# A change to a kernel

A Trainium2 kernel in raw Bass. Each change is traced through the code before it is run; then its result is given, and at the end why.

## The inputs

From the reference program:

~~~python
kernel_name = 'mk_xattn_ffn_d1_seqx_r4_3b9cda'
~~~

The reference program's inputs, by name, type and shape:

~~~text
x: float32 [8, 256, 512]
ctx_2048: float32 [8, 256, 512]
mask_Bx1x2048_fk1: float32 [8, 1, 512]
L0_xattn_Wq: float32 [256, 256]
L0_xattn_bq: float32 [256]
L0_xattn_Wk: float32 [256, 256]
L0_xattn_bk: float32 [256]
L0_xattn_Wv: float32 [256, 256]
L0_xattn_bv: float32 [256]
L0_ffn_router_w: float32 [8, 512]
L0_ffn_shared_gate: float32 [352, 512]
L0_ffn_shared_up: float32 [352, 512]
L0_ffn_shared_down: float32 [512, 352]
L0_ffn_w_gate: float32 [8, 352, 512]
L0_ffn_w_up: float32 [8, 352, 512]
L0_ffn_w_down: float32 [8, 512, 352]
~~~

## The kernel

This version passes the check below. Parts that the changes do not touch are left out, as marked.

~~~python
import concourse.bass as bass
from concourse import mybir
from contextlib import ExitStack
F32 = mybir.dt.float32
BF = mybir.dt.bfloat16
HF = mybir.dt.float16
U32 = mybir.dt.uint32
I32 = mybir.dt.int32
ALU = mybir.AluOpType
ACT = mybir.ActivationFunctionType
AX = mybir.AxisListType
B = 8
T = 512
NU = 16
NG = 32
NE = 8
NTILE = 39
# ... lines 18 to 26 stand in the diff
    def __init__(self):
        self.items = []
    def at(self, when, emit):
        self.items.append((when, len(self.items), emit))
    def run(self, eng):
        for _, _, emit in sorted(self.items, key=lambda x: x[:2]):
            emit(eng)
class Chain:
    def __init__(self, sem):
        self.sem, self.n = sem, 0
    def step(self, eng, ins):
        ins.then_inc(self.sem, 1)
# ... lines 39 to 48 stand in the diff
    stack = ExitStack()
    with stack:
        def sb(name, shape, dt):
            return stack.enter_context(nc.sbuf_tensor(name, shape, dt))
        def sem(name):
            return stack.enter_context(nc.semaphore(name))
        X = sb("X", [128, 16, T], F32)
        ident = sb("ident", [128, 128], F32)
        identb = sb("identb", [128, 128], BF)
        SW = sb("SW", [128, 4384], F32)
        sgw = SW[:, 0:1440].rearrange("p (k i) -> p k i", k=4)
        suw = SW[:, 1440:2848].rearrange("p (k i) -> p k i", k=4)
        sdw = SW[:, 2848:4384].rearrange("p (k i) -> p k i", k=3)
        YB0 = sb("YB0", [128, 8, T], BF)
        BIG = sb("BIG", [128, 8, 4352], BF)
        big = BIG[:, :, :].rearrange("p e n -> p (e n)")
# ... lines 65 to 70 stand in the diff
        E = sb("E", [128, 4, 4, T], F32)
        CT = sb("CT", [128, 2, 2, T], F32)
        XN = sb("XN", [128, 2, 2, T], F32)
        WP = sb("WP", [128, 3072], F32)
        WQ = WP[:, 0:1536].rearrange("p (a b c) -> p a b c", a=3, b=2)
        PT = WP[:, 1536:2560].bitcast(HF).rearrange("p (a b c) -> p a b c", a=2, b=2)
        ML = sb("ML", [128, 2, 4, T], F32)
        MB, U, A = ML[:, 0, 0:2, :], ML[:, 0, 2:4, :], ML[:, 1, 0:2, :]
        RB, T1 = ML[:, 1, 2, :], ML[:, 1, 3, :]
        bvB = sb("bvB", [128, 256], F32)
        bqkc = sb("bqkc", [128, 4], F32)
# ... lines 82 to 90 stand in the diff
        NT = sb("NT", [8, 2, T], HF)
        SM = sb("SM", [128, 32], F32)
        RC = sb("RC", [128, 32], F32)
        ST6 = sb("ST6", [128, 4, 6], F32)
        MV = sb("MV", [128, 4, 2], F32)
        VE = sb("VE", [128, 4], F32)
        R0 = sb("R0", [128, 4], F32)
        RT = sb("RT", [128, 4], F32)
        RR = sb("RR", [128, 2, 4], F32)
        NMR = sb("NMR", [128, 2, 4], F32)
        iotai = sb("iotai", [128, NTILE], I32)
# ... lines 102 to 106 left out
        PS = stack.enter_context(nc.psum_tensor("PS", [128, 8, T], F32))
        AVB = 7
        ef = E[:, :, :, :].rearrange("p a b c -> p (a b c)")
# ... lines 110 to 114 left out
        Y = [CT[:, :, :, :].rearrange("p a b n -> p (a b) n"), XN[:, :, :, :].rearrange("p a b n -> p (a b) n")]
# ... lines 116 to 120 left out
        at = [2944]
# ... lines 122 to 130 left out
        LG = table([T], rows=8)
# ... lines 132 to 146 left out
        XT = [cf[:, 2048 + 1024 * i:3072 + 1024 * i].rearrange("p (k n) -> p k n", k=4) for i in range(2)]
        YS = [xf[:, 1024 * i:1024 * i + 1024].rearrange("p (a n) -> p a n", a=2) for i in range(2)]
        HT = [xf[:, 2048 + 768 * i:2816 + 768 * i].rearrange("p (k n) -> p k n", k=3) for i in range(2)]
        HE = E[:, 2, 0, 0:384].bitcast(BF).rearrange("p (a n) -> p a n", a=2)
        GB = E[:, 0, 0:4, :].rearrange("p a t -> p (a t)").bitcast(BF).rearrange("p (a t) -> p a t", a=8)
        def qb(u):
            return (u % 3 - 1) % 3
        s = {n: sem(n) for n in (
# ... lines 155 to 163 stand in the diff
        s_pw = [sem(f"pw{i}") for i in range(2)]
        s_ld = [sem(f"ld{i}") for i in range(3)]
        s_nl = [sem(f"nl{i}") for i in range(2)]
        s_u = [sem(f"u{i}") for i in range(2)]
        s_ys = [sem(f"ys{i}") for i in range(2)]
        s_xs = [sem(f"xs{i}") for i in range(2)]
        s_g = [sem(f"gth{i}") for i in range(8)]
        pe, act, dve, pool, sp = (Queue() for _ in range(5))
        dch, pch = Chain(s["dch"]), Chain(s["pch"])
        ring, mring = [], []
        for g in range(NG):
            for st in range(4):
                for jj in range(2):
                    ring.append((g / 2 + (st + .5 * jj) * IT, ("x", g, st, jj)))
                    for a in range(2):
# ... lines 179 to 187 stand in the diff
        yi = {name: i for i, (_, name) in enumerate(mring)}
        when_at = {name: t for t, name in ring + mring}
        NRING, NMX = len(ring), len(mring)
        def slot(name):
            return 3 + 2 * (zi[name] % 2)
        def take_slot(e, name):
            if zi[name] >= 2:
                e.wait_ge(s["rc"], zi[name] - 1)
        def take_bank(e, name):
            if yi[name] >= 3:
                e.wait_ge(s["mc"], yi[name] - 2)
# ... lines 199 to 222 left out
            def f(e):
                if i == 0:
                    e.wait_ge(s["fz"], 1)
                e.dma_start(xs[256 * i:256 * i + 256].rearrange("(a p) t -> p a t", p=128), YB0[:, 0:2, :])\
                    .then_inc(s["fill"], 16)
# ... lines 228 to 230 left out
        def load_tm(e):
            m8 = mask.rearrange("b (c t) -> b c t", t=32)
            for b in range(B):
                e.dma_start(TM[:, b, :], m8[b:b + 1].broadcast_to([8, 16, 32])).then_inc(s["tm"], 16)
        sp.at(0.3, load_tm)
        for b in range(2, B):
            sp.at(2 * b - 6 + .02, load_x(b))
# ... lines 238 to 241 left out
        sp.at(10.02, load_shared)
        sp.at(-20, sp_setup)
        def load_expert(i):
            def emit(e):
                e.dma_start(BIG[:, i, :], we[i]).then_inc(s["we"], 16)
# ... lines 247 to 255 stand in the diff
            e.affine_select(out=identh, in_=identh, compare_op=ALU.not_equal, fill=1.0, base=0,
                            pattern=[[-1, 128]], channel_multiplier=1).then_inc(s["id"], 1)
            e.memset(ident[:, :], 0.0).then_inc(s["id"], 1)
            e.wait_ge(s["id"], 3)
            e.affine_select(out=ident[:, :], in_=ident[:, :], compare_op=ALU.not_equal, fill=1.0, base=0,
                            pattern=[[-1, 128]], channel_multiplier=1).then_inc(s["id"], 1)
            e.memset(identb[:, :], 0.0).then_inc(s["id"], 1)
            e.wait_ge(s["id"], 5)
            e.affine_select(out=identb[:, :], in_=identb[:, :], compare_op=ALU.not_equal, fill=1.0, base=0,
                            pattern=[[-1, 128]], channel_multiplier=1).then_inc(s["id"], 1)
            e.iota(iotai[:, :], [[1, NTILE]], base=0, channel_multiplier=0).then_inc(s["id"], 1)
            e.wait_ge(s["id"], 7)
            e.tensor_copy(iotaf[:, :], iotai[:, :]).then_inc(s["id"], 1)
            e.wait_ge(s["id"], 8)
            e.tensor_scalar(rev8[:, :], iotaf[:, 0:8], -1.0, 8.0, ALU.mult, ALU.add).then_inc(s["id"], 1)
# ... lines 271 to 273 left out
        def aux_store(e):
            e.wait_ge(s["ax"], 1)
            def q_row(r, p, k):
                e.dma_start(auxq[:, r, :].rearrange("b (c t) -> b c t", t=32), ZP[:, p, k, :]).then_inc(s["axw"], 16)
            def k_row(r, p):
                e.dma_start(auxk[:, r, :].rearrange("b (c t) -> b c t", t=32), ZP[:, p, 2, :]).then_inc(s["axw"], 16)
# ... lines 280 to 284 left out
            k_row(2, 0)
            k_row(3, 0)
            k_row(4, 1)
            e.dma_start(auxk[:, 0:2, :].rearrange("b r t -> b (r t)"), ef[0:8, 0:512].bitcast(HF))\
                .then_inc(s["axw"], 16)
# ... lines 290 to 295 stand in the diff
            e.wait_ge(s["msk"], 16)
            e.tensor_scalar(Z[:, 0, :], MK[:, :], -1.0, 32000.0, ALU.add, ALU.mult)
            e.tensor_scalar(Z[:, 1, :], MK[:, :], 32000.0, None, ALU.mult)
            dch.step(e, e.tensor_scalar(Z[:, 2, :], MK[:, :], -1.0, 32000.0, ALU.add, ALU.mult))
            dch.step(e, e.tensor_copy(ZP[:, 0, :, :], Z[:, :, :]))
            e.tensor_tensor(ZP[:, 1, :, :], Z[:, :, :], ZP[:, 0, :, :], ALU.subtract).then_inc(s["ax"], 1)
        dve.at(-10.8, dve_aux)
        def norm(n, tA, tP, tB, tN):
            k = 2 if n < 8 else 4
            x0 = 2 * n if n < 8 else 4 * (n - 8)
            def stage_a(e):
# ... lines 307 to 314 left out
                for i in range(k):
                    ins = e.bn_aggr(MV[:, i, :], ST6[:, i, :])
# ... lines 317 to 334 left out
            def normalise(e):
# ... lines 336 to 340 left out
                else:
                    if n >= 10:
                        e.wait_ge(s["gu"], tuse[n - 10] + 1)
                        e.wait_ge(s["ba"], n - 9)
                        e.wait_ge(s["yb"], n - 9)
                    elif n == 8:
                        e.wait_ge(s["mp"], yi["v", 15, 1] + 1)
                        e.wait_ge(s["rp"], zi["k", 15, 1] + 1)
                    else:
                        e.wait_ge(s["rp"], zi["q", 15, 1] + 1)
                    dst = Y[n % 2]
                for i in range(k):
                    ins = e.activation(dst[:, i, :], X[:, x0 + i, :], ACT.Identity,
                                       bias=NMR[:, n % 2, i:i + 1], scale=RR[:, n % 2, i:i + 1])
                ins.then_inc(s["xn"], 1)
            dve.at(tA, stage_a)
            pool.at(tP, stage_p)
# ... lines 358 to 363 stand in the diff
                name = ("qk"[i], w, h)
                cols = slice(256 * h, 256 * h + 256)
                def mm(e):
                    take_slot(e, name)
                    if h == 0:
                        if i == 0:
                            e.wait_ge(s["xn"], b + 1)
                        else:
                            e.wait_ge(s_ct[b % 2], 16 * (b // 2 + 1))
                        if w == 0:
                            e.wait_ge(s["w1"], 16) if i else e.wait_ge(s["w"], 32)
                    for kt in range(2):
                        src = XN[:, b % 2, kt, cols] if i == 0 else CT[:, b % 2, kt, cols]
                        ins = e.matmul(PS[:, slot(name), 0:256], WQ[:, i, kt, 128 * o:128 * o + 128], src,
                                       start=(kt == 0), stop=(kt == 1))
# ... lines 379 to 456 stand in the diff
                e.wait_ge(s_pw[0], 48 * (w + 1))
# ... lines 458 to 475 stand in the diff
                name = ("v", w, j)
                st = 2 * half + j
                bank = yi[name] % 3
                def mm(e):
                    take_bank(e, name)
                    if j == 0:
                        e.wait_ge(s_ct[b % 2], 16 * (b // 2 + 1))
                        if w == 0:
                            e.wait_ge(s["w2"], 16)
                    for kt in range(2):
                        ins = e.matmul(PS[:, bank, 0:256], CT[:, b % 2, kt, 128 * st:128 * st + 128],
                                       WQ[:, 2, kt, :], start=(kt == 0), stop=(kt == 1))
                    ins.then_inc(s["mp"], 1)
# ... lines 489 to 498 left out
                def scale(e):
# ... lines 500 to 506 left out
        def load_ctx(b):
            def emit(e):
                e.wait_ge(s["mp"], yi["v", 2 * b - 3, 1] + 1)
                e.wait_ge(s["rp"], zi["k", 2 * b - 3, 1] + 1)
# ... lines 511 to 514 left out
            sp.at(when_at["v", 2 * b - 3, 1] + .4 * IT, emit)
        def scores_max(g):
            u, j0 = g // 2, 2 * (g % 2)
            for tt in range(4):
                for jj in range(2):
                    for a in range(2):
                        name = ("s", g, tt, jj, a)
# ... lines 522 to 528 stand in the diff
                        def mx(e, tt=tt, jj=jj, a=a, name=name):
                            e.wait_ge(s["mp"], yi[name] + 1)
                            c = 4 * tt + 2 * a + jj
                            e.tensor_reduce(MX[:, g % 2, c:c + 1], PS[:, yi[name] % 3, :], AX.X, ALU.max)\
                                .then_inc(s["mc"], 1)
                        pe.at(when_at[name], mm)
                        dve.at(when_at[name] + DA, mx)
            last = ("s", g, 3, 1, 1)
            def split(e):
                e.wait_ge(s["mc"], yi[last] + 1)
                if g >= 2:
                    e.wait_ge(s["rp"], zi["n", g - 2] + 1)
                top = MX[:, g % 2, :].rearrange("p (t a j) -> p t a j", t=4, a=2)
                p = NMP[:, g % 2, :, :].rearrange("p t (a q j) -> p t a q j", a=2, q=2)
                dch.step(e, e.tensor_scalar(p[:, :, :, 0, :], top, -1 / 32768, None, ALU.mult))
                e.scalar_tensor_tensor(p[:, :, :, 1, :], top, -1 / 32768, p[:, :, :, 0, :], ALU.mult, ALU.subtract)\
                    .then_inc(s["nm"], 1)
# ... lines 546 to 548 left out
            def turn(e):
                take_slot(e, name)
                e.wait_ge(s["nm"], g + 1)
                if g == 0:
                    e.wait_ge(s["id"], 2)
                for tt in range(4):
                    ins = e.transpose(turned[:, 128 * tt:128 * tt + 128], NMP[:, g % 2, tt, :], identh)
                ins.then_inc(s["rp"], 1)
            pe.at(when_at[name], turn)
            def evac(e):
                e.wait_ge(s["rp"], zi[name] + 1)
                if g >= 2:
                    e.wait_ge(s_nl[g % 2], 32 * (g // 2))
                e.activation(NT[:, g % 2, :], turned[:, 0:T], ACT.Copy).then_inc(s["rc"], 1)
# ... lines 563 to 569 stand in the diff
            sp.at(when_at[name] + .3 * IT, place)
        def attend(g):
            u, j0, b = g // 2, 2 * (g % 2), g // 4
            t0 = g / 2
            for st in range(4):
                for jj in range(2):
                    name = ("x", g, st, jj)
                    def mm(e, st=st, jj=jj, name=name):
                        if st == 0 and jj == 0:
                            e.wait_ge(s_nl[g % 2], 32 * (g // 2 + 1))
                        take_slot(e, name)
                        for a in range(2):
                            rows = slice(64 * a, 64 * a + NK)
                            ins = e.matmul(PS[:, slot(name) + a, :],
                                           QK[rows, qb(u), 1, j0 + jj, 128 * st:128 * st + 128],
                                           QK[rows, qb(u), 0, j0 + jj, :], start=True, stop=True)
                        ins.then_inc(s["rp"], 1)
                    pe.at(when_at[name], mm)
                    def ex(e, st=st, jj=jj, name=name):
# ... lines 589 to 594 left out
                        e.activation(E[:, st, 2 * jj:2 * jj + 2, :], PS[:, slot(name):slot(name) + 2, :], ACT.Exp,
                                     scale=1 / 1024).then_inc(s["rc"], 1)
                    act.at(when_at[name] + DA, ex)
                def av(e, st=st):
                    e.wait_ge(s["rc"], zi["x", g, st, 1] + 1)
# ... lines 600 to 606 left out
                    for hh in range(4):
                        ins = e.matmul(PS[32 * hh:32 * hh + 32, AVB, :],
                                       VT[:, b % 2, st, 4 * (g % 4) + hh, :], E[:, st, hh, :],
                                       start=(st == 0), stop=(st == 3))
                    ins.then_inc(s["av"], 1)
                pe.at(t0 + (st + 1.25) * IT, av)
# ... lines 613 to 642 stand in the diff
                    e.wait_ge(s["rw"], 16 * u)
                if u == 0:
                    e.wait_ge(s["tm"], 16 * B)
                dch.step(e, e.reciprocal(RC[:, :], SM[:, :]))
                e.tensor_tensor(RC[:, :], RC[:, :], TM[:, b, :], ALU.mult).then_inc(s["rr"], 1)
            dve.at(t0 + 14.9 / 32, recip)
            def spread(e):
                e.wait_ge(s["rr"], u + 1)
                e.dma_start(recs[u], RC[:, :]).then_inc(s["rw"], 16)
                e.wait_ge(s["rw"], 16 * (u + 1))
                if u:
                    e.wait_ge(s["a"], u)
                e.dma_start(RB[:, :], recs[u].rearrange("(h o c) t -> h o (c t)", o=1, c=16)
                            .broadcast_to([8, 16, T])).then_inc(s["rb"], 16)
# ... lines 657 to 668 stand in the diff
            norm(b, 2 * b - 5 + .70, 2 * b - 5 + .75, 2 * b - 4 + .31, 2 * b - 4 + .40)
# ... lines 670 to 676 stand in the diff
            load_ctx(b)
        for g in range(NG):
            scores_max(g)
            attend(g)
        for u in range(NU):
            finish_unit(u)
        seq = [("T", 0, 0), ("T", 0, 1), ("T", 1, 0), ("G", 0, 2), ("T", 1, 1), ("G", 0, 0), ("T", 2, 0), ("R", 0),
               ("G", 1, 2), ("T", 2, 1), ("T", 3, 0), ("R", 1), ("T", 3, 1), ("G", 2, 2), ("R", 2), ("G", 3, 2), ("R", 3),
# ... lines 685 to 712 left out
        def turn_block(blk, j):
            item = ("T", blk, j)
            pair = 2 * (gi[item] % 2)
            def mm(e):
                if blk == 0 and j == 0:
                    e.wait_ge(s["mc"], NMX)
                    e.wait_ge(s["rc"], NRING)
                    e.wait_ge(s["ave"], NG)
                wait_pair(e, item)
                e.wait_ge(s["xn"], 8 + blk + 1)
                for k in (2 * j, 2 * j + 1):
                    for nt in range(4):
                        ins = e.transpose(PS[:, pair + k % 2, 128 * nt:128 * nt + 128],
                                          Y[blk % 2][:, nt, 128 * k:128 * k + 128], ident[:, :])
                ins.then_inc(s["gu"], 1)
# ... lines 728 to 734 left out
        def shared_gate_up(blk, it):
# ... lines 736 to 738 left out
            def mm(c, k):
                def f(e):
                    if c == 0 and k == 0:
                        wait_pair(e, item)
                        e.wait_ge(s["te"], 2 * (blk + 1))
                        if blk == 0:
                            e.wait_ge(s["sw"], 48)
                    wide = w + 8 if it == 2 and c == 0 else w
                    ins = e.matmul(PS[0:wide, pair + c, :], (sgw, suw)[c][:, k, 128 * it:128 * it + wide],
                                   yT[blk][:, k, :], start=(k == 0), stop=(k == 3))
                    if c == 1 and k == 3:
                        ins.then_inc(s["gu"], 1)
                return f
# ... lines 752 to 796 left out
            def mm(e):
                e.wait_ge(s["lg"], blk + 1)
                if r >= 4:
                    e.wait_ge(s["de"], r - 3)
                for nt in range(4):
                    ins = e.transpose(PS[:, bank, 8 * nt:8 * nt + 8], LG[:, 128 * nt:128 * nt + 128],
                                      ident[0:8, 0:8])
                ins.then_inc(s["dn"], 1)
# ... lines 805 to 809 left out
                e.tensor_copy(LT, PS[:, bank, 0:32].rearrange("p (a b) -> p a b", a=4)).then_inc(s["de"], 1)
                e.wait_ge(s["de"], r + 1)
                dch.step(e, e.tensor_reduce(LM, LT, AX.X, ALU.max))
                e.tensor_tensor(LE, LT, bc(LM), ALU.subtract).then_inc(s["le"], 1)
# ... lines 814 to 832 left out
        def route():
# ... lines 834 to 839 left out
            def mm(e):
                e.wait_ge(s["M"], 1)
                e.wait_ge(s["tr"], 4)
                if r >= 4:
                    e.wait_ge(s["de"], r - 3)
                m = MM.rearrange("p a b -> p (a b)")
                e.matmul(PS[:, bank, 0:128], tri, m, start=True, stop=True)
                e.matmul(PS[:, bank, 128:256], ones, m, start=True, stop=True).then_inc(s["dn"], 1)
            pe.at(when(item), mm)
            def slots(e):
# ... lines 850 to 853 left out
                e.tensor_copy(TT, PS[:, bank, 128:256].rearrange("p (a b) -> p a b", a=16)).then_inc(s["de"], 1)
                e.wait_ge(s["de"], r + 1)
                def running(src, a, b, n):
                    d = 1
                    while d < n:
# ... lines 859 to 861 left out
                        src = dst
# ... lines 863 to 902 left out
        def shared_down(blk, nt):
            item = ("D", blk, nt)
            r = dq[item]
            bank = 4 + r % 4
            def mm(e):
# ... lines 908 to 917 left out
                for it in range(3):
                    h = HS2[0:96, H2[blk], n] if it == 2 else \
                        HS[:, blk, it, n] if blk < 2 else E[:, 1, 2 * (blk - 2) + it, n]
                    ins = e.matmul(PS[:, bank, :], h, sdw[0:IW[it], it, :], start=(it == 0), stop=(it == 2))
# ... lines 922 to 927 left out
                e.scalar_tensor_tensor(acc, PS[:, bank, :], 0.5, acc, ALU.mult, ALU.add).then_inc(s["de"], 1)
            dve.at(when(item) + .7 * dt_, evac)
        def add_base(blk):
            def f(e):
                e.wait_ge(s["xn"], 8 + blk + 1)
                for nt in range(4):
                    ins = e.tensor_tensor(X[:, 4 * blk + nt, :], X[:, 4 * blk + nt, :], Y[blk % 2][:, nt, :], ALU.add)
                ins.then_inc(s["ba"], 1)
            return f
        def narrow(blk):
            def f(e):
                e.wait_ge(s["xn"], 8 + blk + 1)
                if blk == 0:
                    e.wait_ge(s["fill"], 16 * NP)
                if blk == 2:
                    e.wait_ge(s["pt0"], NU)
# ... lines 944 to 951 stand in the diff
            if q[0] == "T":
                turn_block(q[1], q[2])
            elif q[0] == "G":
                shared_gate_up(q[1], q[2])
            elif q[0] == "R":
# ... lines 957 to 964 left out
        t0 = when(("G", 0, 0))
        norm(11, t0 + .8 * dt_, t0 + .85 * dt_, t0 + .9 * dt_, when(("G", 1, 2)) + .56 * dt_)
        act.at(when(("T", 0, 1)) + .55 * dt_, narrow(0))
        act.at(when(("T", 1, 1)) + .55 * dt_, narrow(1))
        act.at(when(("G", 2, 2)) + .55 * dt_, narrow(2))
        act.at(when(("G", 3, 2)) + .55 * dt_, narrow(3))
        pool.at(14.9, add_base(0))
        pool.at(15.2, add_base(1))
        pool.at(t0 + .9 * dt_, add_base(2))
        pool.at(t0 + .95 * dt_, add_base(3))
        def early_expert(i):
# ... lines 976 to 981 stand in the diff
            return f
        for i in range(7):
            pool.at(15.3 if i == 0 else 16.95 + i / 1000 if i < 4 else t0 + (.86 + i / 1000) * dt_, early_expert(i))
        expert, regs = {}, []
        def load_slots(j):
            def f(e):
                if j == 0:
                    e.wait_ge(s["sc"], 16 * 32)
                    e.wait_ge(s["ba"], 3)
                    e.wait_ge(s["yb"], 3)
                    e.wait_ge(s["gu"], tuse[2] + 1)
                if j >= 2:
                    e.wait_ge(s["xt"], j - 1)
                e.dma_start(XS[j % 2], xs[256 * j:256 * j + 256].rearrange("(a p) t -> p a t", p=128))\
                    .then_inc(s_xs[j % 2], 16)
            sp.at(tb + j - 1.5, f)
        def turn_slots(j):
            bank = PS[:, 6, :].bitcast(BF)
            def mm(e):
                e.wait_ge(s_xs[j % 2], 16 * (j // 2 + 1))
                if j == 0:
                    e.wait_ge(s["de"], ndq)
                    e.wait_ge(s["id"], 6)
                else:
                    e.wait_ge(s["xte"], j)
                for k in range(4):
                    for a in range(2):
                        ins = e.transpose(bank[:, 256 * k + 128 * a:256 * k + 128 * a + 128],
                                          XS[j % 2][:, a, 128 * k:128 * k + 128], identb[:, :])
                ins.then_inc(s["xt"], 1)
# ... lines 1012 to 1018 left out
        def gate_up(j, a):
            q = 2 * j + a
            def mm(e):
# ... lines 1022 to 1035 left out
                for c in range(2):
                    for k in range(4):
                        ins = e.matmul(PS[:, 2 * a + c, 0:352], XT[j % 2][:, k, 128 * a:128 * a + 128],
# ... lines 1039 to 1060 left out
        def turn_hidden(j, a):
            q = 2 * j + a
            bank = PS[:, 7, :].bitcast(BF)[:, 0:768].rearrange("p (k a n) -> p k a n", k=3, a=2)
            def mm(e):
                if q == 0:
                    e.wait_ge(s["hp"], 1)
                    e.wait_ge(s["de"], ndq)
                else:
                    e.wait_ge(s["hte"], q)
                e.wait_ge(s["h2"], q + 1)
                for k in range(3):
                    ins = e.transpose(bank[:, k, a, :], HE[:, a, 128 * k:128 * k + 128], identb[:, :])
                ins.then_inc(s["ht"], 1)
# ... lines 1074 to 1087 left out
            def mm(e):
                e.wait_ge(s["hte"], r + 1)
                if r >= 2:
                    e.wait_ge(s["de2"], r - 1)
                for it in range(3):
                    ins = e.matmul(PS[:, 4 + a, :], HT[j % 2][:, it, 128 * a:128 * a + 128],
                                   big[:, bass.ds(expert[r] + (2816 + 512 * it), 512)],
                                   start=(it == 0), stop=(it == 2))
                ins.then_inc(s["d2"], 1)
# ... lines 1097 to 1120 left out
        te = tb + NP + 3.0
        def gather(i, c):
            n = 2 * i + c
            def f(e):
                if n == 0:
                    e.wait_ge(s_ys[0], 8 * NP)
                    e.wait_ge(s_ys[1], 8 * NP)
                    e.wait_ge(s["h"], len(hq))
                if n >= 8:
                    e.wait_ge(s["ga"], n - 7)
                e.indirect_dma_start(GB[:, n % 8, :], None, ys,
                                     bass.IndirectOffsetOnAxis(ap=SL[:, c, i:i + 1], axis=0)).then_inc(s_g[n % 8], 16)
# ... lines 1133 to 1203 left out
~~~

## The check

Each version is built for the chip and then run in the instruction-level simulator with its race detector on. The run must end, and the outputs must be finite and agree with the reference within bounds. A version can fail by a data race, a semaphore race, a deadlock, NaN or inf, wrong values, a read of memory that it has not written, or a refusal by the build. The simulator fills memory that was never written with NaN and refuses most reads of bytes that still belong to an earlier tile.

## Change 1, to the kernel above

~~~diff
--- before.py
+++ after.py
@@ -18,9 +18,9 @@
 NP = 20
 NPRE = 3
 NX = 53
-NK = 55
 QP = (0, 1, 0)
 KP = (0, 0, 1)
+NK = 55
 IT = 1 / 8
 IW = (128, 128, 96)
 class Queue:
@@ -39,10 +39,10 @@
         self.n += 1
         eng.wait_ge(self.sem, self.n)
 def xattn_moe(nc, x, ctx, mask, maskc, wqkv, bqk, bv, sg, su, sd, we, out):
-    prt = nc.dram_tensor("scr_parts", (NU, 2, 8, 48, T), HF, kind="Internal").ap()
+    prt = nc.dram_tensor("scr_parts", (NU, 2, 8, NK, T), HF, kind="Internal").ap()
     auxq = nc.dram_tensor("scr_auxq", (B, 5, T), HF, kind="Internal").ap()
     auxk = nc.dram_tensor("scr_auxk", (B, 7, T), HF, kind="Internal").ap()
-    sums = nc.dram_tensor("scr_sums", (NU, 8, T), F32, kind="Internal").ap()
+    usc = nc.dram_tensor("scr_u", (NU, 2, 128, T), F32, kind="Internal").ap()
     recs = nc.dram_tensor("scr_recs", (NU, 128, 32), F32, kind="Internal").ap()
     xs = nc.dram_tensor("scr_xs", (256 * NP, T), BF, kind="Internal").ap()
     ys = nc.dram_tensor("scr_ys", (128 * NTILE, T), BF, kind="Internal").ap()
@@ -65,6 +65,8 @@
         QK = big[:, 0:12288].bitcast(HF).rearrange("p (a b c d) -> p a b c d", a=3, b=2, c=4)
         identh = big[:, 12288:12416].bitcast(HF)
         SQ = big[:, 13312:15360].bitcast(F32).rearrange("p (a t) -> p a t", a=2)
+        SQW = big[:, 15360:17408].bitcast(F32).rearrange("p (i k c) -> p i k c", i=2, k=2)
+        OO = big[:, 17408:17664].bitcast(F32)
         late = big[:, 24576:34816].bitcast(F32)
         VT = late[:, 0:4096].rearrange("p (a b c d) -> p a b c d", a=2, b=4, c=16)
         FB = late[:, 4096:5120].rearrange("p (a t) -> p a t", a=2)
@@ -82,9 +84,10 @@
         smc = sb("smc", [128, 32], F32)
         TM = sb("TM", [128, B, 32], F32)
         zero = sb("zero", [128, 1], F32)
-        PK = sb("PK", [128, 2], F32)
-        RO = sb("RO", [128, 2], F32)
-        PW = sb("PW", [128, 3], F32)
+        few = big[:, 17664:17792].bitcast(F32)
+        SQA = few[:, 0:4].rearrange("p (a k) -> p a k", a=2)
+        NQK, BB, PW, IQ, KN = few[:, 4:8], few[:, 8:12], few[:, 12:16], few[:, 16:18], few[:, 18:20]
+        COL = few[:, 20:36].rearrange("p (a k) -> p a k", a=2)
         mhalf = sb("mhalf", [128, 4], F32)
         MX = sb("MX", [128, 2, 16], F32)
         NMP = sb("NMP", [128, 2, 4, 8], HF)
@@ -155,9 +158,9 @@
             "we", "fill", "fz", "tr", "M", "rt", "sc", "yb", "xt", "xte", "g2", "th2", "h2", "d2", "de2", "ga", "hp", "ht", "hte",
             "w1", "w2", "tm", "fr0", "fr1", "pt0", "pt1",
             "w", "sw", "msk", "ax", "axw", "id", "vt1", "cst", "nm", "av",
-            "rp", "rc", "mp", "mc", "pk", "ro",
+            "rp", "rc", "mp", "mc", "oo", "sw2", "sqa", "bal0", "knd", "krd", "krr", "bal", "axp", "axp0", "ua",
             "ave", "vs", "sr", "rr", "rw", "rb", "a", "lnA", "lnP", "lnB", "xn",
-            "dch", "pch", "gu", "te", "th", "h", "lg", "dn", "de", "ba", "y", "le", "rx", "out", "c1")}
+            "dch", "pch", "gu", "te", "th", "h", "lg", "dn", "de", "ba", "y", "le", "rx", "out")}
         s_x = [sem(f"x{i}") for i in range(B)]
         s_ct = [sem(f"ct{i}") for i in range(2)]
         s_mb = [sem(f"mb{i}") for i in range(2)]
@@ -179,9 +182,12 @@
                         mring.append((g / 2 - 1 + (st + .1 + .5 * jj + .01 * a) * IT, ("s", g, st, jj, a)))
             ring.append((g / 2 - 1 + 5.75 * IT, ("n", g)))
         for w in range(NU):
-            ring += [(w - 3 + 2.75 * IT, ("q", w, 0)), (w - 3 + 3.75 * IT, ("q", w, 1)),
-                     (w - 3 + 4.75 * IT, ("k", w, 0)), (w - 3 + 6.75 * IT, ("k", w, 1))]
-            mring += [(w - 2 + .75 * IT, ("v", w, 0)), (w - 2 + 7.75 * IT, ("v", w, 1))]
+            ring += [(w - 3 + 3.75 * IT, ("q", w, 0)), (w - 3 + 4.75 * IT, ("q", w, 1)),
+                     (w - 3 + 6.75 * IT, ("k", w, 0)), (w - 3 + 7.75 * IT, ("k", w, 1))]
+            mring += [(w - 2 + .75 * IT, ("v", w, 0)), (w - 2 + 2.75 * IT, ("v", w, 1))]
+        mring.append((-3 + 3.6 * IT, ("w",)))
+        for b in range(B):
+            mring.append((2 * b - 3 + 3.7 * IT if b == 0 else 2 * b - 4 + 5.8 * IT, ("f", b)))
         ring.sort()
         mring.sort()
         zi = {name: i for i, (_, name) in enumerate(ring)}
@@ -247,9 +253,9 @@
             return emit
         def pool_setup(e):
             e.memset(mhalf[:, :], -0.5)
-            e.memset(PW[:, 0:1], -0.25)
-            e.memset(PW[:, 1:2], 0.25)
-            e.memset(PW[:, 2:3], -1.0)
+            e.memset(PW[:, 0:2], -0.25)
+            e.memset(PW[:, 2:4], 0.25)
+            e.memset(OO, 1.0).then_inc(s["oo"], 1)
             e.memset(zero[:, :], 0.0)
             e.memset(identh, 0.0).then_inc(s["id"], 1)
             e.wait_ge(s["id"], 1)
@@ -290,6 +296,19 @@
             e.dma_start(auxk[:, 5:7, :].rearrange("b r t -> b (r t)"), ef[0:8, 512:1024].bitcast(HF))\
                 .then_inc(s["axw"], 16)
         pool.at(-12.5, aux_store)
+        def aux_place(b):
+            def f(e):
+                if b < 2:
+                    e.wait_ge(s["axw"], 10 * 16)
+                for i in range(2):
+                    n = 7 if i else 5
+                    src = (auxq, auxk)[i][b].rearrange("(o r) t -> o r t", o=1).broadcast_to([8, n, T])
+                    for o in range(2):
+                        e.dma_start(prt[2 * b + o, i, :, 48:48 + n, :], src).then_inc(s["axp" if b else "axp0"], 16)
+            return f
+        pool.at(-12.4, aux_place(0))
+        for b in range(1, B):
+            sp.at(-1 + .1 if b == 1 else 2 * b - 4 + .1, aux_place(b))
         def dve_aux(e):
             e.memset(ef[0:8, 0:512].bitcast(HF), 32000.0)
             e.memset(ef[0:8, 512:1024].bitcast(HF), 32768.0)
@@ -358,6 +377,85 @@
             dve.at(tB, stage_b)
             act.at(tN, normalise)
         DA = .2 * IT
+        def weight_norms():
+            name = ("w",)
+            bank = yi[name] % 3
+            def squares(e):
+                e.wait_ge(s["w"], 32)
+                e.activation(SQW[:, 0, :, :], WQ[:, 0, :, :], ACT.Square)
+                e.wait_ge(s["w1"], 16)
+                e.activation(SQW[:, 1, :, :], WQ[:, 1, :, :], ACT.Square).then_inc(s["sw2"], 1)
+            act.at(-15, squares)
+            def mm(e):
+                e.wait_ge(s["sw2"], 1)
+                e.wait_ge(s["oo"], 1)
+                for i in range(2):
+                    for o in range(2):
+                        for kt in range(2):
+                            ins = e.matmul(PS[:, bank, 2 * i + o:2 * i + o + 1], SQW[:, i, kt, 128 * o:128 * o + 128],
+                                           OO[:, 0:1], start=(kt == 0), stop=(kt == 1))
+                ins.then_inc(s["mp"], 1)
+            pe.at(when_at[name], mm)
+            def fetch(e):
+                e.wait_ge(s["mp"], yi[name] + 1)
+                dch.step(e, e.tensor_copy(NQK, PS[:, bank, 0:4]))
+                e.tensor_tensor(BB, bqkc[:, :], bqkc[:, :], ALU.mult)
+                e.tensor_scalar(NQK[:, 0:2], NQK[:, 0:2], 131072.0, None, ALU.mult).then_inc(s["mc"], 1)
+            dve.at(when_at[name] + DA, fetch)
+            def base_q(e):
+                e.wait_ge(s["mc"], yi[name] + 1)
+                pch.step(e, e.tensor_scalar(BB, BB, 512.0, None, ALU.mult))
+                pch.step(e, e.tensor_tensor(IQ, NQK[:, 0:2], BB[:, 0:2], ALU.add))
+                pch.step(e, e.tensor_scalar(IQ, IQ, 1e-30, None, ALU.max))
+                pch.step(e, e.tensor_tensor(IQ, IQ, PW[:, 0:2], ALU.pow))
+                pch.step(e, e.tensor_scalar(IQ, IQ, 8.0, None, ALU.mult))
+            pool.at(when_at[name] + .3 * IT, base_q)
+        def balance(b):
+            name = ("f", b)
+            bank = yi[name] % 3
+            r8, bq, sk, bk = (COL[:, b % 2, 2 * i:2 * i + 2] for i in range(4))
+            def squares(e):
+                e.wait_ge(s_ct[b % 2], 16 * (b // 2 + 1))
+                if b >= 2:
+                    e.wait_ge(s["mp"], yi["f", b - 2] + 1)
+                for kt in range(2):
+                    ins = e.activation(SQ[:, kt, :], CT[:, b % 2, kt, :], ACT.Square,
+                                       accum_out=SQA[:, b % 2, kt:kt + 1])
+                ins.then_inc(s["sqa"], 1)
+            act.at(-14 if b == 0 else when_at[name] - 1.2 * IT, squares)
+            def mm(e):
+                take_bank(e, name)
+                e.wait_ge(s["sqa"], b + 1)
+                for kt in range(2):
+                    ins = e.matmul(PS[:, bank, 0:1], OO, SQA[:, b % 2, kt:kt + 1], start=(kt == 0), stop=(kt == 1))
+                ins.then_inc(s["mp"], 1)
+            pe.at(when_at[name], mm)
+            def fetch(e):
+                e.wait_ge(s["mp"], yi[name] + 1)
+                if b:
+                    e.wait_ge(s["krd"], b)
+                e.tensor_tensor(KN, NQK[:, 2:4], PS[:, bank, 0:1].broadcast_to([128, 2]), ALU.mult)\
+                    .then_inc(s["mc"], 1)
+            dve.at(when_at[name] + DA, fetch)
+            def ratio(e):
+                e.wait_ge(s["mc"], yi[name] + 1)
+                if b >= 2:
+                    e.wait_ge(s["rc"], zi["k", 2 * b - 3, 1] + 1)
+                pch.step(e, e.tensor_tensor(KN, KN, BB[:, 2:4], ALU.add))
+                pch.step(e, e.tensor_scalar(KN, KN, 1e-30, None, ALU.max))
+                pch.step(e, e.tensor_tensor(KN, KN, PW[:, 2:4], ALU.pow))
+                e.tensor_tensor(r8, KN, IQ, ALU.mult).then_inc(s["krd"], 1)
+            pool.at(when_at[name] + .31 * IT, ratio)
+            def invert(e):
+                e.wait_ge(s["krd"], b + 1)
+                e.reciprocal(sk, r8).then_inc(s["krr"], 1)
+            dve.at(when_at[name] + .6 * IT, invert)
+            def columns(e):
+                e.wait_ge(s["krr"], b + 1)
+                e.tensor_tensor(bq, bqkc[:, 0:2], r8, ALU.mult)
+                pch.step(e, e.tensor_scalar(sk, sk, 256.0, None, ALU.mult))
+                e.tensor_tensor(bk, bqkc[:, 2:4], sk, ALU.mult).then_inc(s["bal"], 1)
+            pool.at(when_at[name] + .32 * IT, columns)
         def project_qk(w, i):
             b, o = w // 2, w % 2
             def half(h):
@@ -379,78 +477,42 @@
                     ins.then_inc(s["rp"], 1)
                 pe.at(when_at[name], mm)
                 def evac(e):
-                    if w == 0 and i == 0 and h == 0:
-                        e.wait_ge(s["w"], 32)
-                        e.activation(bqkc[:, 0:2], bqkc[:, 0:2], ACT.Copy, scale=8.0).then_inc(s["c1"], 1)
-                        e.activation(bqkc[:, 2:4], bqkc[:, 2:4], ACT.Copy, scale=32.0).then_inc(s["c1"], 1)
-                        e.wait_ge(s["c1"], 2)
                     e.wait_ge(s["rp"], zi[name] + 1)
+                    e.wait_ge(s["bal"], b + 1)
                     if w and h == 0:
                         e.wait_ge(s["fr%d" % i], w)
                     e.activation(FB[:, i, cols], PS[:, slot(name), 0:256], ACT.Identity,
-                                 bias=bqkc[:, 2 * i + o:2 * i + o + 1], scale=32.0 if i else 8.0).then_inc(s["rc"], 1)
+                                 bias=COL[:, b % 2, 4 * i + 2 + o:4 * i + 3 + o],
+                                 scale=COL[:, b % 2, 4 * i + o:4 * i + o + 1]).then_inc(s["rc"], 1)
                 act.at(when_at[name] + DA, evac)
             half(0)
             half(1)
-        def split_unit(w):
+        def split_part(w, i):
             b = w // 2
-            key = when_at["k", w, 1]
+            name = ("qk"[i], w, 1)
+            chain = pch if w or i else dch
+            t1 = T1[:, :] if w or i else ef[:, 7168:7680]
+            fr, pt = s["fr%d" % i], s["pt%d" % i]
             z = zero[:, 0:1].broadcast_to([128, T])
-            def peak(e):
-                e.wait_ge(s["rc"], zi["k", w, 1] + 1)
+            def split(e):
+                e.wait_ge(s["rc"], zi[name] + 1)
+                e.wait_ge(s_mb[b % 2], 16 * (b // 2 + 1))
+                if w == 0:
+                    e.wait_ge(s["id"], 1)
                 if w:
-                    e.wait_ge(s["ro"], w)
-                else:
-                    e.wait_ge(s["id"], 1)
-                if w == 0:
-                    dch.step(e, e.tensor_tensor(SQ[:, :, :], FB[:, :, :], FB[:, :, :], ALU.mult))
-                    e.tensor_reduce(PK[:, :], SQ[:, :, :], AX.X, ALU.add).then_inc(s["pk"], 1)
-                    return
-                pch.step(e, e.tensor_tensor(SQ[:, :, :], FB[:, :, :], FB[:, :, :], ALU.mult))
-                n = T // 2
-                while n > 1:
-                    pch.step(e, e.tensor_tensor(SQ[:, :, 0:n], SQ[:, :, 0:n], SQ[:, :, n:2 * n], ALU.add))
-                    n //= 2
-                e.tensor_tensor(PK[:, :], SQ[:, :, 0], SQ[:, :, 1], ALU.add).then_inc(s["pk"], 1)
-            (pool if w else dve).at(key + .4 * IT, peak)
-            def balance(e):
-                e.wait_ge(s["pk"], w + 1)
-                if w:
-                    e.wait_ge(s["fr0"], w)
-                    e.wait_ge(s["fr1"], w)
-                pch.step(e, e.tensor_scalar(PK[:, :], PK[:, :], 1e-30, None, ALU.max))
-                pch.step(e, e.tensor_tensor(PK[:, :], PK[:, :], PW[:, 0:2], ALU.pow))
-                pch.step(e, e.tensor_tensor(RO[:, 0:1], PK[:, 0:1], PK[:, 1:2], ALU.mult))
-                pch.step(e, e.tensor_tensor(PK[:, 0:1], RO[:, 0:1], PW[:, 2:3], ALU.pow))
-                pch.step(e, e.tensor_tensor(PK[:, 1:2], RO[:, 0:1], PK[:, 0:1], ALU.mult))
-                pch.step(e, e.tensor_scalar(PK[:, 1:2], PK[:, 1:2], -1.0, 2.0, ALU.mult, ALU.add))
-                e.tensor_tensor(RO[:, 1:2], PK[:, 0:1], PK[:, 1:2], ALU.mult).then_inc(s["ro"], 1)
-            pool.at(key + .41 * IT, balance)
-            def split(i):
-                chain = pch if w or i else dch
-                t1 = T1[:, :] if w or i else ef[:, 7168:7680]
-                fr, pt = s["fr%d" % i], s["pt%d" % i]
-                def f(e):
-                    e.wait_ge(s["ro"], w + 1)
-                    e.wait_ge(s_mb[b % 2], 16 * (b // 2 + 1))
-                    if w:
-                        e.wait_ge(pt, w)
-                        e.wait_ge(s_pw[i], 48 * w)
-                        e.wait_ge(s["pt%d" % (1 - i)], w + i)
-                    e.tensor_tensor(t1, FB[:, i, :], RO[:, i:i + 1].broadcast_to([128, T]), ALU.mult).then_inc(fr, 1)
-                    e.wait_ge(fr, w + 1)
-                    chain.step(e, e.tensor_tensor(t1, t1, MB[:, b % 2, :], ALU.mult))
-                    chain.step(e, e.tensor_tensor(PT[:, i, 0, :], t1, z, ALU.add))
-                    e.tensor_tensor(PT[:, i, 1, :], t1, PT[:, i, 0, :], ALU.subtract).then_inc(pt, 1)
-                (pool if w or i else dve).at(key + (.42 + .01 * i) * IT, f)
-                def write(e):
-                    e.wait_ge(pt, w + 1)
-                    for m in range(3):
-                        e.dma_start(prt[w, i, :, 16 * m:16 * m + 16, :], PT[:, i, (QP, KP)[i][m], :])\
-                            .then_inc(s_pw[i], 16)
-                sp.at(key + (3.2 + 1.4 * i) * IT, write)
-            split(0)
-            split(1)
+                    e.wait_ge(pt, w)
+                    e.wait_ge(s_pw[i], 48 * w)
+                    e.wait_ge(s["pt%d" % (1 - i)], w + i)
+                e.tensor_tensor(t1, FB[:, i, :], MB[:, b % 2, :], ALU.mult).then_inc(fr, 1)
+                e.wait_ge(fr, w + 1)
+                chain.step(e, e.tensor_tensor(PT[:, i, 0, :], t1, z, ALU.add))
+                e.tensor_tensor(PT[:, i, 1, :], t1, PT[:, i, 0, :], ALU.subtract).then_inc(pt, 1)
+            (pool if w or i else dve).at(when_at[name] + .4 * IT, split)
+            def write(e):
+                e.wait_ge(pt, w + 1)
+                for m in range(3):
+                    e.dma_start(prt[w, i, :, 16 * m:16 * m + 16, :], PT[:, i, (QP, KP)[i][m], :]).then_inc(s_pw[i], 16)
+            sp.at(when_at[name] + 1.7 * IT, write)
         def load_unit(w):
             b = w // 2
             def emit(e):
@@ -458,18 +520,13 @@
                 e.wait_ge(s_pw[1], 48 * (w + 1))
                 if w >= 3:
                     e.wait_ge(s["rp"], zi["x", 2 * w - 5, 3, 1] + 1)
-                if w == 0:
-                    e.wait_ge(s["axw"], 10 * 16)
-                done = s_ld[w % 3]
+                e.wait_ge(s["axp"], 64 * b) if b else e.wait_ge(s["axp0"], 64)
                 for i in range(2):
-                    src = prt[w, i].rearrange("(j a) m t -> a m j t", a=2)
-                    aux = (auxq, auxk)[i][b].rearrange("r (o t) -> r o t", o=1)
-                    n = 7 if i else 5
+                    src = prt[w, i].rearrange("(j a) r t -> a r j t", a=2)
+                    n = NK if i else NX
                     for a in range(2):
-                        e.dma_start(QK[64 * a:64 * a + 48, qb(w), i, :, :], src[a]).then_inc(done, 16)
-                        e.dma_start(QK[64 * a + 48:64 * a + 48 + n, qb(w), i, :, :], aux.broadcast_to([n, 4, T]))\
-                            .then_inc(done, 16)
-            sp.at(w - 2 + 4.7 * IT, emit)
+                        e.dma_start(QK[64 * a:64 * a + n, qb(w), i, :, :], src[a, 0:n]).then_inc(s_ld[w % 3], 16)
+            sp.at(w - 2 + 2.9 * IT, emit)
         def project_v(w):
             b, half = w // 2, w % 2
             def part(j):
@@ -522,7 +579,7 @@
                         def mm(e, tt=tt, jj=jj, a=a, name=name):
                             take_bank(e, name)
                             if g % 2 == 0 and tt == jj == a == 0:
-                                e.wait_ge(s_ld[u % 3], 8 * 16 * (u // 3 + 1))
+                                e.wait_ge(s_ld[u % 3], 4 * 16 * (u // 3 + 1))
                             rows = slice(64 * a, 64 * a + NX)
                             e.matmul(PS[:, yi[name] % 3, :], QK[rows, qb(u), 0, j0 + jj, 128 * tt:128 * tt + 128],
                                      QK[rows, qb(u), 1, j0 + jj, :], start=True, stop=True).then_inc(s["mp"], 1)
@@ -563,7 +620,7 @@
             act.at(when_at[name] + DA, evac)
             def place(e):
                 e.wait_ge(s["rc"], zi[name] + 1)
-                e.wait_ge(s_ld[u % 3], 8 * 16 * (u // 3 + 1))
+                e.wait_ge(s_ld[u % 3], 4 * 16 * (u // 3 + 1))
                 for a in range(2):
                     e.dma_start(QK[64 * a + NX:64 * a + NK, qb(u), 0, j0:j0 + 2, :], NT[4 * a:4 * a + 4, g % 2, :])\
                         .then_inc(s_nl[g % 2], 16)
@@ -613,30 +670,28 @@
             def evac(e):
                 e.wait_ge(s["av"], 4 * g + 4)
                 if g >= 2:
-                    e.wait_ge(s_u[g % 2], 80 * (g // 2))
+                    e.wait_ge(s_u[g % 2], 16 * (g // 2))
                 e.activation(U[:, g % 2, :], PS[:, AVB, :], ACT.Copy).then_inc(s["ave"], 1)
             act.at(t0 + 4.6 * IT, evac)
             def move(e):
                 e.wait_ge(s["ave"], g + 1)
-                if g % 2 == 0 and u >= 2:
-                    e.wait_ge(s["a"], u - 1)
-                if u == 0 and g == 0:
-                    e.wait_ge(s["ax"], 1)
-                for hh in range(4):
-                    m = 64 * (g % 2) + 16 * hh
-                    e.dma_start(A[m:m + 16, u % 2, :], U[32 * hh:32 * hh + 16, g % 2, :]).then_inc(s_u[g % 2], 16)
-                e.dma_start(sums[u, 2 * j0:2 * j0 + 4], U[16:128:32, g % 2, :]).then_inc(s_u[g % 2], 16)
+                e.dma_start(usc[u, g % 2], U[:, g % 2, :]).then_inc(s_u[g % 2], 16)
             sp.at(t0 + 5.2 * IT, move)
         def finish_unit(u):
             b, o = u // 2, u % 2
             t0 = u + 1 + 6 / 32
             def read(e):
-                e.wait_ge(s_u[0], 80 * (u + 1))
-                e.wait_ge(s_u[1], 80 * (u + 1))
+                e.wait_ge(s_u[0], 16 * (u + 1))
+                e.wait_ge(s_u[1], 16 * (u + 1))
                 if u:
                     e.wait_ge(s["rr"], u)
-                e.dma_start(SM[:, :], sums[u].rearrange("h (c t) -> (h c) t", t=32)).then_inc(s["sr"], 16)
-            sp.at(t0 + 5 / 32, read)
+                src = usc[u].rearrange("g (h d) t -> (g h) d t", d=32)
+                e.dma_start(SM[:, :], src[:, 16, :].rearrange("h (c t) -> h c t", t=32)).then_inc(s["sr"], 16)
+                if u == 0:
+                    e.wait_ge(s["ax"], 1)
+                if u >= 2:
+                    e.wait_ge(s["a"], u - 1)
+                e.dma_start(A[:, u % 2, :], src[:, 0:16, :]).then_inc(s["ua"], 16)
             def recip(e):
                 e.wait_ge(s["sr"], 16 * (u + 1))
                 if u:
@@ -657,12 +712,14 @@
             sp.at(t0 + 17.5 / 32, spread)
             def add(e):
                 e.wait_ge(s["rb"], 16 * (u + 1))
-                e.wait_ge(s_u[0], 80 * (u + 1))
-                e.wait_ge(s_u[1], 80 * (u + 1))
+                e.wait_ge(s["ua"], 16 * (u + 1))
                 e.wait_ge(s["xn"], b + 1)
                 pch.step(e, e.tensor_tensor(RB[:, :], A[:, u % 2, :], RB[:, :], ALU.mult))
                 e.tensor_tensor(X[:, u, :], X[:, u, :], RB[:, :], ALU.add).then_inc(s["a"], 1)
             pool.at(t0 + 24 / 32, add)
+        weight_norms()
+        for b in range(B):
+            balance(b)
         norm(0, -12, -13, -11, -11)
         norm(1, -1.5, -1.45, -1.4, -1.35)
         for b in range(2, B):
@@ -670,7 +727,8 @@
         for w in range(NU):
             project_qk(w, 0)
             project_qk(w, 1)
-            split_unit(w)
+            split_part(w, 0)
+            split_part(w, 1)
             project_v(w)
             load_unit(w)
         for b in range(2, B):
@@ -944,8 +1002,8 @@
                     e.wait_ge(s["pt1"], NU)
                 if blk == 3:
                     e.wait_ge(s["ave"], NG)
-                    e.wait_ge(s_u[0], 80 * NU)
-                    e.wait_ge(s_u[1], 80 * NU)
+                    e.wait_ge(s_u[0], 16 * NU)
+                    e.wait_ge(s_u[1], 16 * NU)
                 e.activation(YBF[blk], Y[blk % 2], ACT.Copy).then_inc(s["yb"], 1)
             return f
         for q in seq + last:
@@ -976,6 +1034,8 @@
             def f(e):
                 if i <= 2:
                     e.wait_ge(s["rp"], zi["x", 31 if i else 29, 3, 1] + 1)
+                if i == 3:
+                    e.wait_ge(s["rc"], zi["k", 15, 1] + 1)
                 if i >= 5:
                     e.wait_ge(s["av"], 4 * NG)
                 load_expert(i)(e)
~~~

### Trace

1. Hunks in order.
   - Constants: `NK = 55` moves below `KP`.
   - DRAM: `prt` rows go 48 to `NK`; `sums` goes; `usc` (NU, 2, 128, T) F32 comes.
   - `SQW` is big 15360:17408, `OO` 17408:17664, `few` 17664:17792 (with `SQA`, `NQK`, `BB`, `PW`, `IQ`, `KN`, `COL`). `PK`, `RO` and the old `PW` go.
   - Semaphores: `pk`, `ro`, `c1` go; `oo`, `sw2`, `sqa`, `bal`, `krd`, `krr`, `axp`, `axp0`, `ua` and others come.
   - Rings: q, k, v times shift; `("w",)` and `("f", b)` join `mring`.
   - `pool_setup` writes `PW` and `OO`; `aux_place` is new.
   - `weight_norms` and `balance` are new; the q/k evacuation reads `COL`.
   - `split_part` replaces `split_unit`; `load_unit` makes 4 DMAs, so `s_ld` thresholds go 128 to 64.
   - `move` makes one DMA to `usc`, so `s_u` counts go 80 to 16. `read` loads both SM and A. `add` waits on `ua`.
   - `narrow` thresholds and `early_expert(3)` follow.

2. `NK` is used only inside functions after the module constants, so moving it changes nothing. Aliases: `few` has 128 BF = 64 F32 columns, and the last use is `few[:, 20:36]`. `SQW` needs 2*2*256 = 1024 F32 = 2048 BF, which is 15360:17408. `OO` is 256 BF = 128 F32 columns. `SQ` ends at 15360. None of these overlap, and `late` starts at 24576.

3. Ring indices. `("w",)` stands at -3 + .45 = -2.55 and `("f", 0)` at -2.5375; the first v is at -1.906. So `yi` is 0 for w, 1 for f0 and 2 for the first v. Does `weight_norms` need `take_bank`? That call waits only from index 3, so its omission is harmless. Each of the two increments `mp` and `mc` once, in ring order: w fetch makes mc 1 and f0 fetch makes it 2.

4. Who fills the operands of the weight matmul? ACT `squares` waits `w` 32 and `w1` 16 and then raises `sw2`; ACT is strict FIFO and the increment sits on the second square. `OO` raises `oo` on its memset. The matmul output is one fp32 column per (i, o) in one bank, each group closed before the next opens with `start`. `fetch` copies with `dch.step` before scaling NQK, and BB precedes the increment on DVE. `base_q` waits `mc` 1. The data is in place.

5. `balance(0)`: `squares` waits `s_ct[0]` 16 and writes SQA; the matmul waits `sqa` 1; the DVE product raises `mc` to 2; `ratio` raises `krd`, `invert` raises `krr`, `columns` raises `bal`. Could Pool and DVE block each other? Pool stops in `columns` at -2.4975 until DVE `invert` at -2.4625. The printed DVE items between them are none: the DVE part of `split_part(0, 0)` comes at about -2.36. The cycle is not there.

6. Slot reuse, middle trip b = 2: `squares` waits `mp` past f0 before overwriting SQA slot 0; `fetch` waits `krd` 2 before KN is rewritten; `ratio` waits `rc` past `("k", 1, 1)`, the last reader of COL slot 0. For b = 7 the wait is `("k", 11, 1)`, again the last user of slot 1. These lines cover the reuse.

7. `aux_place(0)` runs on Pool at -12.4, after `aux_store` at -12.5, waits `axw` 160 and issues 2*2 = 4 DMAs on `axp0` = 64. `load_unit` for b = 0 waits 64. For b = 1 the SP copy at -0.9 brings `axp` to 64, and `load_unit(2)` stands at +.36; for b = 7 it needs 448 = 7*64. Rows: q has 48 + 5 = 53 = `NX`, k has 48 + 7 = 55 = `NK`. All loaded rows are written.

8. `load_unit` now issues 2*2 = 4 DMAs, and `4 * 16 * (u // 3 + 1)` matches in both readers. `place` writes rows 53 and 54 of q, which the load leaves alone.

9. `split_part`: for w = 0, i = 0 it runs on DVE with t1 in `ef`, otherwise on Pool with T1. It waits `rc` for the second half, `pt`, `s_pw` 48w and the other `pt` at w + i. T1 alternates: i = 0 of w waits `pt1` >= w, and i = 1 waits `pt0` >= w + 1. Pool places q (w - 3 + .594 + .05) before k, so these waits run forward. The FB release through `fr` still matches the evacuation's `fr%d` wait of w.

10. `move` for g = 0 waits `ave` 1 and raises `s_u[0]` by 16; unit u uses g = 2u and 2u + 1, so each `s_u` reaches 16(u + 1). `evac` at g >= 2 waits 16*(g // 2). The counts agree.

11. `finish_unit`: who issues `read`? The old text had `sp.at(t0 + 5 / 32, read)` right after the function. The hunk removes that line along with the `sums` read, and the new lines end at `e.dma_start(A[:, u % 2, :], src[:, 0:16, :]).then_inc(s["ua"], 16)`, followed directly by `def recip(e):`. Is it re-added further down? The remaining registrations in `finish_unit` are `dve.at(t0 + 14.9 / 32, recip)`, `sp.at(t0 + 17.5 / 32, spread)` and `pool.at(t0 + 24 / 32, add)`. The header's 28 new lines are all accounted for, the rest of the body is printed, and `read` is a local name. So `read` is defined and never emitted for any u.

12. Consequences for u = 0. `recip` begins `e.wait_ge(s["sr"], 16 * (u + 1))`, that is `sr` >= 16. The only printed increment of `sr` was in `read`, so it stays 0. DVE stops at that wait. `rr` never reaches 1, so SP stops in `spread` at `e.wait_ge(s["rr"], u + 1)`. Pool cannot pass `add` on `rb` 16; `ua` 16 is missing too. DVE no longer reduces maxima, so `mc` stalls and PE stops in `take_bank`. Nothing clears this.

13. Could something fail before t about 1.65? SM and A are never read, because their readers sit behind these waits. The expert loads over `OO` and `few` come at t0 + .86*dt_, far later, and on the blocked Pool queue. The new operands (SBUF on Pool, PSUM only on DVE and ACT, fp32 matmul into PSUM) are legal. Some `norm` lines are left out, and nothing printed there touches the new names.

14. Weighing: the balance chain and its COL reuse look ordered. The missing registration of `read` is certain on every schedule and blocks DVE, SP and Pool at unit 0. The forecast is a hang at the wait on `sr`.

Verdict before the run: it deadlocks (chance of passing: 3 in 100).

### Result

The version failed with a semaphore race.

~~~text
SemaphoreRace: SP (I-139) waits for semaphore $148 axp >= 64, which can be met by SP (I-86) (incremented it to 16), SP (I-87) (incremented it to 32), SP (I-88) (incremented it to 48), SP (I-89) (incremented it to 64) and also by SP (I-116) (incremented it to 80), SP (I-117) (incremented it to 96), SP (I-118) (incremented it to 112), SP (I-119) (incremented it to 128): on hardware the wait may pass after either.
~~~

## Trying a fix

The message says that SP's wait `axp` >= 64 (I-139) can be met by I-86 to I-89 or, with some of them unfinished, by I-116 to I-119. `aux_place(1)` stands at -0.9, `aux_place(2)` at 0.1 and `load_unit(2)` at 0.3625, so SP issues eight DMAs on `axp` before waiting for the first four. The change's `aux_place` sets this off: nothing orders one batch's increments behind the previous batch's. A repair can supply that order; a wait in `aux_place` covers both loads of every batch and keeps the schedule. The same slip stands in `read`: `read(u + 1)` raises `ua` without a wait on `ua` of unit u, and after the last `write` no printed line orders it. Step 11's missing registration of `read` is a second fault, and mended too.

~~~diff
--- before.py
+++ after.py
@@ -301,4 +301,6 @@
                 if b < 2:
                     e.wait_ge(s["axw"], 10 * 16)
+                else:
+                    e.wait_ge(s["axp"], 64 * (b - 1))
                 for i in range(2):
                     n = 7 if i else 5
@@ -692,5 +694,8 @@
                 if u >= 2:
                     e.wait_ge(s["a"], u - 1)
+                if u:
+                    e.wait_ge(s["ua"], 16 * u)
                 e.dma_start(A[:, u % 2, :], src[:, 0:16, :]).then_inc(s["ua"], 16)
+            sp.at(t0 + 5 / 32, read)
             def recip(e):
                 e.wait_ge(s["sr"], 16 * (u + 1))
~~~

Each batch's four increments on `axp` now follow the full count of the batch before, so 64 * b has one meaning. Each `ua` increment likewise follows its predecessor. `read` returns at u + 1.34, after the second `move` at u + 1.15 and before `recip` at u + 1.65, so `sr` and `ua` are raised. All added waits look back to DMAs already issued, so no cycle is expected. The risk is a fault in the balance chain or in left-out lines that the early stop hid. Chance of passing: 77 in 100.

The patched version passed the check.

The run confirms that the whole patch passes; it was not run on a chip. It cures the `axp` race by ordering each batch's count behind the one before, and registers `read` again. No run tested the `ua` wait or the registration alone. The new waits order the counts of consecutive `aux_place` batches on `axp`, and those of the copies into `A` of units 13 to 15 with the copy before each; the earlier copies were already ordered. "both loads of every batch" is too wide: batch 0 counts on `axp0`, and the new wait starts at b = 2.

## Why change 1 failed

An increment that a wait does not count is safe when it is ordered after the wait, or after the increments that the wait counted. Issue order on SP gives neither for DMAs in flight. Before the change `load_unit` copied the aux rows straight from `auxq` and `auxk`, behind one fixed total, `axw` 160, so no per-batch count was needed.

The second fault has its own rule: a function in a queue-built kernel emits nothing until it is registered, and a wait on its increments then never ends.

A chip could be harmed by a count like the first, where nothing else orders the DMAs. The Trainium skill's DMA page says that completion is not FIFO per issuing engine, and that a shared semaphore can pass before the earlier DMA has landed. No chip run of this kernel shows it.

The trace in hindsight. Step 7 went wrong. It set "the SP copy at -0.9 brings `axp` to 64, and `load_unit(2)` stands at +.36" and closed with "All loaded rows are written". It matched totals and did not place `aux_place(2)`, which stands between the two.

Step 13 repeated the miss: it looked for an earlier failure but not for a shared DMA count.

The fault of step 11 is real in the text, and the patched version adds `sp.at(t0 + 5 / 32, read)`. Its place for u = 0 is about 1.34, after the race, so the hang was not run.

No step asked about `ua` once `read` is registered. The printed wait of `read(u + 1)` for `a` >= u shows only that `add(u - 1)` is over. Up to u = 11 the k `write` of unit u + 4 stands before it on SP and waits for a Pool split placed after `add(u)`. For later units the patched version's new wait on `ua` in `read(u + 1)`, for `16 * (u + 1)`, supplies the order.

To carry over. When several batches of DMAs count on one semaphore, lay the batches and the waits out in the issuing queue's order, and check that the next batch cannot be issued before the wait for the previous one has passed, or before that previous batch has landed; matching totals do not show this.
